# A change to a kernel

A Trainium2 kernel in Tile for eight cores. Each change is traced through the code before it is run; then its result is given, and at the end why.

## The inputs

From the reference program:

~~~python
kernel_name = 'mk_xattn_ffn_d1_seqx_r8_72af74'
~~~

The reference program's inputs, by name, type and shape, before any split over the cores:

~~~text
x: bfloat16 [4, 512, 128]
ctx_1024: bfloat16 [4, 77, 128]
L0_xattn_Wq: bfloat16 [128, 128]
L0_xattn_Wk: bfloat16 [128, 128]
L0_xattn_Wv: bfloat16 [128, 128]
L0_xattn_gru_wih: bfloat16 [384, 128]
L0_xattn_gru_whh: bfloat16 [384, 128]
L0_xattn_gru_bih: bfloat16 [384]
L0_xattn_gru_bhh: bfloat16 [384]
L0_xattn_slot_norm_w: bfloat16 [128]
L0_xattn_input_norm_w: bfloat16 [128]
L0_ffn_Wg: bfloat16 [128, 8]
L0_ffn_Wu: bfloat16 [8, 128, 256]
L0_ffn_Wd: bfloat16 [8, 256, 128]
L0_ffn_W1: bfloat16 [128, 256]
L0_ffn_W2: bfloat16 [256, 128]
~~~

## The kernel

This version passes the check below.

~~~python
import concourse.bass as bass
import concourse.tile as tile
from concourse import mybir
from concourse.libnrt import (
    PhysicalAddress,
    get_dma_mask_from_physical,
    logical_to_physical_core_id,
)
from concourse.masks import make_identity
F32 = mybir.dt.float32
BF = mybir.dt.bfloat16
ALU = mybir.AluOpType
ACTF = mybir.ActivationFunctionType
AX = mybir.AxisListType
ENG = mybir.EngineType
P = 128
D = 128
M = 77
H = 256
E = 8
SCALE = D ** -0.5
EPS_HI, EPS_LO = 9.98377799987793e-07, 1.622538547962904e-09
LN_SCALE = -0.5 * 4.852030263919617
LN_SET = "natural_log_exp_and_others"
TANH_SET = "exp_and_others"
GELU_SET = "gelu_and_others"
def input_shard_spec():
    return {
        "x": (("core_a", "core_b"), "hbm", None),
        "ctx_1024": (("core_a", "core_b"), None, None),
    }
def route(arm, rank, n, skew=False):
    base = arm.logical - arm.logical % 8
    dst = logical_to_physical_core_id(base + rank, arm.node_id_4, trn_type="TRN2")
    mask = get_dma_mask_from_physical(int(arm) % 128, dst)
    got = [e for e in range(16) if mask >> e & 1]
    got = got[-n:] if skew else got[:n]
    assert len(got) == n
    return PhysicalAddress.from_phys(dst).pnc, sum(1 << e for e in got)
def kernel(tc: tile.TileContext, ins: dict, outs: list) -> None:
    nc = tc.nc
    ins = {k: v[:] for k, v in ins.items()}
    x = ins["x"]
    ctx = ins["ctx_1024"]
    out = outs[0][:]
    V, S, G, T = nc.vector, nc.scalar, nc.gpsimd, nc.tensor
    from contextlib import ExitStack
    es = ExitStack()
    with es:
        es.enter_context(tc.manual_schedule(engines={ENG.PE, ENG.Activation, ENG.DVE, ENG.SP}))
        cst = es.enter_context(tc.sbuf_pool(name="cst", bufs=1))
        wk = es.enter_context(tc.sbuf_pool(name="wk", bufs=2))
        xt = cst.tile([P, 2, D], BF, name="xt")
        ctx_sb = cst.tile([M, D], BF, name="ctx_sb")
        wk_ = cst.tile([P, D], BF, name="wk_")
        wq_ = cst.tile([P, D], BF, name="wq_")
        wv_ = cst.tile([P, D], BF, name="wv_")
        wih = cst.tile([P, 3, D], BF, name="wih")
        whh = cst.tile([P, 3, D], BF, name="whh")
        brow = cst.tile([2, 3, D], BF, name="brow")
        bhn = cst.tile([P, 1], BF, name="bhn")
        wn0 = cst.tile([P, 1], BF, name="wn0")
        wn1 = cst.tile([P, 1], BF, name="wn1")
        wg = cst.tile([P, E], BF, name="wg")
        wu = cst.tile([P, E + 1, 2 * D], BF, name="wu")
        wd = cst.tile([P, E + 1, 2, D], BF, name="wd")
        nc.sync.dma_start(out=xt[:], in_=x[0].rearrange("(p u) d -> p u d", u=2))
        S.dma_start(out=wq_[:], in_=ins["L0_xattn_Wq"])
        nc.sync.dma_start(out=wk_[:], in_=ins["L0_xattn_Wk"])
        nc.sync.dma_start(out=wn1[:], in_=ins["L0_xattn_input_norm_w"].rearrange("(d o) -> d o", o=1))
        S.dma_start(out=ctx_sb[:], in_=ctx[0])
        nc.sync.dma_start(out=wih[:], in_=ins["L0_xattn_gru_wih"].rearrange("(c p) d -> p c d", p=P))
        nc.sync.dma_start(out=wn0[:], in_=ins["L0_xattn_slot_norm_w"].rearrange("(d o) -> d o", o=1))
        nc.sync.dma_start(out=wv_[:], in_=ins["L0_xattn_Wv"])
        nc.sync.dma_start(out=whh[:], in_=ins["L0_xattn_gru_whh"].rearrange("(c p) d -> p c d", p=P))
        nc.sync.dma_start(out=brow[0:1], in_=ins["L0_xattn_gru_bih"].rearrange("(o c d) -> o c d", o=1, c=3))
        nc.sync.dma_start(out=brow[1:2], in_=ins["L0_xattn_gru_bhh"].rearrange("(o c d) -> o c d", o=1, c=3))
        nc.sync.dma_start(out=bhn[:], in_=ins["L0_xattn_gru_bhh"][2 * D : 3 * D].rearrange("(d o) -> d o", o=1))
        nc.sync.dma_start(out=wg[:], in_=ins["L0_ffn_Wg"])
        def load_ffn():
            V.memset(wu[:, 0, 0:2], 0.0)
            for e in (slice(0, 3), slice(3, 6), slice(6, E)):
                nc.sync.dma_start(out=wu[:, e], in_=ins["L0_ffn_Wu"][e].rearrange("e d f -> d e f"))
            nc.sync.dma_start(out=wu[:, E], in_=ins["L0_ffn_W1"])
            for e in (slice(0, 3), slice(3, 6), slice(6, E)):
                nc.sync.dma_start(out=wd[:, e], in_=ins["L0_ffn_Wd"][e].rearrange("e (p c) d -> p e c d", c=2))
            nc.sync.dma_start(out=wd[:, E], in_=ins["L0_ffn_W2"].rearrange("(p c) d -> p c d", c=2))
        S.preload_act_table_set(LN_SET)
        idb = cst.tile([P, P], BF, name="idb")
        make_identity(nc, idb[:])
        every = [cst.tile([64, 8, 2, D], BF, name=f"every{t}") for t in range(2)]
        ones = cst.tile([P, P], BF, name="ones")
        V.memset(ones[:], 1.0)
        rcv = cst.tile([M, 6], F32, name="rcv")
        V.memset(rcv[:], 0.0)
        e1 = cst.tile([P, 2], F32, name="e1")
        V.memset(e1[:, 0:1], 1e-11)
        V.memset(e1[:, 1:2], 1e-5)
        eps6 = cst.tile([P, 1], F32, name="eps6")
        V.memset(eps6[:], 1e-6)
        lns = cst.tile([M, 1], F32, name="lns")
        V.memset(lns[:], LN_SCALE)
        invd = cst.tile([P, P], BF, name="invd")
        V.memset(invd[:], 1.0 / D)
        half = cst.tile([2, H], BF, name="half")
        V.memset(half[:], 0.5)
        onr = cst.tile([2, H], BF, name="onr")
        V.memset(onr[:], 1.0)
        cmat = cst.tile([P, P], BF, name="cmat")
        nhalf = cst.tile([P, 2], F32, name="nhalf")
        V.memset(nhalf[:], -0.5)
        epsr = cst.tile([1, P], F32, name="epsr")
        V.memset(epsr[:], 1.0)
        epl = cst.tile([2, M], BF, name="epl")
        V.memset(epl[:], EPS_LO)
        V.memset(epl[0:1], EPS_HI)
        eps2 = cst.tile([1, 2], F32, name="eps2")
        V.memset(eps2[:], 1e-6)
        epsd = cst.tile([2, D], BF, name="epsd")
        V.memset(epsd[:], 3.7103891372680664e-06)
        V.memset(epsd[0:1], 0.0031585693359375)
        snd = cst.tile([M, 6], F32, name="snd")
        for t in range(2):
            G.tensor_copy(every[t][0:1, 0, 0, 0:1], idb[0:1, 0:1])
            G.memset(every[t][:].rearrange("q r u d -> q (r u d)").bitcast(F32), 0.0)
        cc = es.enter_context(
            tc.collective(replica_groups=[list(range(8))], shared_outs=[rcv[:], every[0][:], every[1][:]], sems=9)
        )
        def swap(km, kz):
            n = 2
            for arm in tc.SwitchCoreId([ENG.Pool], n=512):
                pnc, mask = route(arm, (arm.logical % 8) ^ 1, n)
                for k in (km, kz):
                    cc.remote_dma(
                        rcv[:, k : k + 1], snd[:, k : k + 1], remote_sem=cc.sems[k],
                        pid=pnc, routing_id=arm.pa.rid, dma_engine_mask=mask,
                    )
            for k in (km, kz):
                cc.wait_inc(cc.sems[k], n, acquire=[rcv[:, k : k + 1]])
        gmat = cst.tile([P, M], BF, name="gmat")
        vw = cst.tile([M, 3 * D], BF, name="vw")
        whT = cst.tile([P, 3, D], BF, name="whT")
        wiT = cst.tile([P, 3, D], BF, name="wiT")
        bm = cst.tile([P, 3 * D], BF, name="bm")
        h16 = cst.tile([P, H], BF, name="h16")
        hhf = cst.tile([P, H], BF, name="hhf")
        xT = cst.tile([P, H], BF, name="xT")
        zh = cst.tile([P, H], BF, name="zh")
        p16 = cst.tile([P, H], BF, name="p16")
        rsc = cst.tile([M, 1], F32, name="rsc")
        rss = cst.tile([M, 1], F32, name="rss")
        ctxs = cst.tile([M, D], BF, name="ctxs")
        ctxT2 = cst.tile([P, M], BF, name="ctxT2")
        wgf = cst.tile([P, E], F32, name="wgf")
        bhh_n = cst.tile([P, 1], F32, name="bhh_n")
        sl = [slice(t * P, (t + 1) * P) for t in range(2)]
        def reorder(dst, src):
            V.tensor_copy(
                dst[:].rearrange("p (t u q) -> p u t q", t=2, u=2),
                src[:].rearrange("p (u t q) -> p u t q", t=2, u=2),
            )
        ps1_cm = tc.psum_pool(name="ps1", bufs=1)
        ps1 = ps1_cm.__enter__()
        def bank(tag, shape, dt=F32):
            return ps1.tile(shape, dt, name="ps_" + tag, tag=tag)
        wide = ones[:].rearrange("p (o d) -> p o d", o=1).broadcast_to([P, 4, P])
        def warm(n, cut=4):
            for k in range(n):
                m = cut if k == n - 1 else 4
                T.matmul(idle[:, 0:m], ones[:], wide[:, 0:m], start=True, stop=True)
        idle = bank("c", [P, 4, P])
        warm(6)
        ap = bank("r1", [P, D])
        T.matmul(ap[:], wk_[:], wq_[:], start=True, stop=True)
        st = cst.tile([P, 2, 6], F32, name="st")
        ag = cst.tile([P, 2, 2], F32, name="ag")
        for t in range(2):
            V.bn_stats(st[:, t], xt[:, t])
        for t in range(2):
            V.bn_aggr(ag[:, t], st[:, t])
        lva = cst.tile([P, 2, 2], F32, name="lva")
        vr = cst.tile([P, 2, 2], F32, name="vr")
        S.activation(lva[:, 0], ag[:, :, 1], ACTF.Ln, scale=1.0 + 1e-6, bias=e1[:, 0:1])
        S.activation(vr[:, 0], lva[:, 0], ACTF.Exp, scale=-0.5)
        aT = cst.tile([P, D], BF, name="aT")
        S.copy(aT[:], ap[:])
        wn1f = cst.tile([P, 1], F32, name="wn1f")
        ctp = bank("r0", [P, M], BF)
        T.transpose(ctp[:], ctx_sb[:], idb[0:M, 0:M])
        warm(1, cut=3)
        ctxT = cst.tile([P, M], BF, name="ctxT")
        V.tensor_copy(wn1f[:], wn1[:])
        sn = cst.tile([P, 2, D], BF, name="sn")
        snT = cst.tile([P, H], BF, name="snT")
        gp = bank("x0", [P, M])
        snp = bank("x1", [P, H], BF)
        for t in range(2):
            V.tensor_scalar(sn[:, t], xt[:, t], ag[:, t, 0:1], vr[:, 0, t : t + 1], ALU.subtract, ALU.mult)
        S.activation(ctxT[:], ctp[:], ACTF.Copy, scale=wn1f[:])
        T.transpose(snp[:, sl[0]], sn[:, 0], idb[:])
        T.matmul(gp[:], aT[:], ctxT[:], start=True, stop=True)
        T.transpose(snp[:, sl[1]], sn[:, 1], idb[:])
        V.tensor_copy(gmat[:], gp[:])
        V.tensor_scalar(
            snT[:].rearrange("p (t u q) -> p u t q", t=2, u=2),
            snp[:].rearrange("p (u t q) -> p u t q", t=2, u=2), wn0[:], None, ALU.mult,
        )
        wTp = bank("z", [P, 3, D], BF)
        for c in range(3):
            T.transpose(wTp[:, c], wih[:, c], idb[:])
        sraw = bank("s", [M, H])
        T.matmul(sraw[:], gmat[:], snT[:], start=True, stop=True)
        warm(1)
        h0 = cst.tile([P, 2, D], BF, name="h0")
        hp = bank("b", [P, H], BF)
        junk = wk.tile([M, D], F32, name="junk")
        cms = wk.tile([M, 1], F32, name="cms")
        lrc = wk.tile([M, 1], F32, name="lrc")
        S.activation(lva[:, 1], ag[:, :, 1], ACTF.Ln, bias=e1[:, 1:2])
        S.activation(vr[:, 1], lva[:, 1], ACTF.Exp, scale=-0.5)
        S.activation(junk[:], ctx_sb[:], ACTF.Square, accum_out=cms[:])
        S.activation(lrc[:], cms[:], ACTF.Ln, scale=1.0 / D, bias=eps6[0:M])
        S.activation(rss[:], lrc[:], ACTF.Exp, scale=-0.5, bias=lns[:])
        S.activation(wiT[:, 0:2], wTp[:, 0:2], ACTF.Copy, scale=0.5)
        S.copy(wiT[:, 2], wTp[:, 2])
        S.activation(rsc[:], lrc[:], ACTF.Exp, scale=-0.5)
        for t in range(2):
            V.tensor_scalar(h0[:, t], xt[:, t], ag[:, t, 0:1], vr[:, 1, t : t + 1], ALU.subtract, ALU.mult)
        bp = bank("r1", [P, 3 * D])
        T.matmul(bp[:], wv_[:], wiT[:].rearrange("p c d -> p (c d)"), start=True, stop=True)
        for it in range(3):
            last = it == 2
            km, kz = 2 * it, 2 * it + 1
            nmx = snd[:, km : km + 1]
            zz = snd[:, kz : kz + 1]
            ee = wk.tile([M, H], BF, name="ee")
            if it == 0:
                nm0 = wk.tile([M, 1], F32, name="nm0")
                V.tensor_reduce(nm0[:], sraw[:], AX.X, ALU.max, negate=True)
                V.tensor_scalar(nmx, nm0[:], rss[:], None, ALU.mult)
                V.tensor_copy(bm[:], bp[:])
                S.activation(ee[:], sraw[:], ACTF.Exp, bias=nmx, scale=rss[:], accum_out=zz)
            else:
                rsb = wk.tile([M, H], F32, name="rsb")
                ssn = wk.tile([M, H], F32, name="ssn")
                mx = wk.tile([M, 2], F32, name="mx")
                for t in range(2):
                    S.activation(msb[t][:], msb[t][:], ACTF.Ln)
                for t in range(2):
                    S.activation(rsb[:, sl[t]], msb[t][:], ACTF.Exp, scale=-0.5)
                    V.tensor_tensor_reduce(
                        ssn[:, sl[t]], sraw[:, sl[t]], rsb[:, sl[t]], 1.0, -3.0e38, ALU.mult, ALU.max, mx[:, t : t + 1]
                    )
                V.tensor_scalar(nmx, mx[:, 0:1], mx[:, 1:2], -1.0, ALU.max, ALU.mult)
                S.activation(ee[:], ssn[:], ACTF.Exp, bias=nmx, accum_out=zz)
            swap(km, kz)
            if it == 0:
                for t in range(2):
                    T.transpose(hp[:, sl[t]], h0[:, t], idb[:])
                wTp2 = bank("x0", [P, 3, D], BF)
                for c in range(3):
                    T.transpose(wTp2[:, c], whh[:, c], idb[:])
                warm(2)
                vp = bank("r0", [M, 3 * D])
                T.matmul(vp[:], ctxT[:], bm[:], start=True, stop=True)
            ff = wk.tile([M, 1], F32, name="ff")
            S.activation(ff[:], rcv[:, km : km + 1], ACTF.Exp, scale=-1.0, bias=nmx)
            if it == 0:
                reorder(h16, hp)
                S.activation(vw[:], vp[:], ACTF.Copy, scale=rsc[:])
            zhp = bank("z", [P, 2, H])
            zp, hnp = zhp[:, 0], zhp[:, 1]
            xps, rps = [None, None], [None, None]
            def reset_bias(t):
                rps[t] = bank(f"r{t}", [P, P])
                T.matmul(rps[t][:], brow[:, 0], half[:, 0:P], start=True, stop=False)
            def reset_state(t):
                T.matmul(rps[t][:], whT[:, 0], h16[:, sl[t]], start=False, stop=True)
            def new_bias(t):
                xps[t] = bank(f"x{t}", [P, P])
                T.matmul(xps[t][:], brow[0:1, 2], onr[0:1, 0:P], start=True, stop=True)
            def update_bias():
                T.matmul(zp, brow[:, 1], half[:], start=True, stop=True, skip_group_check=True)
            def update_state():
                T.matmul(zp, whT[:, 1], h16[:], start=False, stop=True, skip_group_check=True)
            def new_half():
                for t in range(2):
                    T.matmul(xps[t][:], idb[:], hns[:, sl[t]], start=False, stop=True, skip_group_check=True)
            def new_state():
                T.matmul(hnp, whT[:, 2], h16[:], start=it > 0, stop=True, skip_group_check=True)
            rpb = bank("b", [P, 2 * P])
            rp = rpb[:, 0:2]
            def sums_floor():
                T.matmul(rp, epsr[:], eps2[:], start=True, stop=True)
            if it == 0:
                update_bias()
                new_bias(1)
                reset_bias(1)
                sums_floor()
            else:
                new_state()
                update_bias()
                update_state()
                new_bias(0)
                new_bias(1)
                for t in range(2):
                    reset_bias(t)
                    reset_state(t)
                warm(4)
                sums_floor()
            hns = wk.tile([P, H], BF, name="hns")
            if it > 0:
                V.tensor_scalar(hhf[:], h16[:], 0.5, None, ALU.mult)
                V.tensor_scalar(hns[:], hnp, bhh_n[:], None, ALU.add)
            S.preload_act_table_set(GELU_SET if last else TANH_SET)
            zt = wk.tile([M, 1], F32, name="zt")
            V.scalar_tensor_tensor(zt[:], rcv[:, kz : kz + 1], ff[:], zz, ALU.mult, ALU.add)
            w16 = wk.tile([M, 1], BF, name="w16")
            with nc.allow_low_precision(reason="matmul operand"):
                V.reciprocal(w16[:], zt[:])
            if it == 0:
                V.tensor_scalar(whT[:], wTp2[:], 0.5, None, ALU.mult)
                load_ffn()
                V.tensor_scalar(bhh_n[:], bhn[:], 0.5, None, ALU.mult)
            for t in range(2):
                T.matmul(rp[:, t : t + 1], ee[:, sl[t]], w16[:], start=False, stop=True, skip_group_check=True)
            if it == 0:
                update_state()
                reset_state(1)
            else:
                warm(1)
            vwz = wk.tile([M, 3 * D], BF, name="vwz")
            if it > 0:
                V.tensor_scalar(vwz[:], vw[:], w16[:], None, ALU.mult)
            rr = wk.tile([P, 2], BF, name="rr")
            with nc.allow_low_precision(reason="matmul operand"):
                V.reciprocal(rr[:], rp)
            if it == 0:
                V.tensor_scalar(vwz[:], vw[:], w16[:], None, ALU.mult)
                V.tensor_scalar(ctxs[:], ctx_sb[:], rss[:], None, ALU.mult)
            rrb = [rpb[0:M, P : 2 * P], bank("s", [M, P])[:]]
            for t in range(2):
                T.matmul(rrb[t], rr[:, t : t + 1].broadcast_to([P, M]), idb[:], start=True, stop=True, skip_group_check=True)
            if it == 0:
                reset_bias(0)
                reset_state(0)
                new_state()
            else:
                warm(2, cut=3)
            pp = wk.tile([M, H], BF, name="pp")
            tr = wk.tile([P, H], BF, name="tr")
            t1 = wk.tile([P, H], BF, name="t1")
            nn = wk.tile([P, H], BF, name="nn")
            tz = wk.tile([P, H], BF, name="tz")
            def new_update(t):
                T.matmul(xps[t][:], vwz[:, 2 * D : 3 * D], pp[:, sl[t]], start=False, stop=True, skip_group_check=True)
            for t in range(2):
                V.tensor_tensor(pp[:, sl[t]], ee[:, sl[t]], rrb[t], ALU.mult)
                T.matmul(rps[t][:], vwz[:, 0:D], pp[:, sl[t]], start=False, stop=True, skip_group_check=True)
                if it > 0:
                    new_update(t)
            if it == 0:
                new_bias(0)
                for t in range(2):
                    new_update(t)
            if it == 0:
                V.tensor_scalar(hns[:], hnp, bhh_n[:], None, ALU.add)
            T.matmul(zp, vwz[:, D : 2 * D], pp[:], start=False, stop=True, skip_group_check=True)
            new_half()
            for t in range(2):
                S.activation(tr[:, sl[t]], rps[t][:], ACTF.Tanh)
                V.tensor_tensor(t1[:, sl[t]], tr[:, sl[t]], hns[:, sl[t]], ALU.mult)
            if it == 0:
                ctp2 = bank("r1", [P, M], BF)
                T.transpose(ctp2[:], ctxs[:], idb[0:M, 0:M])
                V.tensor_scalar(hhf[:], h16[:], 0.5, None, ALU.mult)
                V.tensor_scalar(ctxT2[:], ctp2[:], wn1f[:], None, ALU.mult)
            for t in range(2):
                T.matmul(xps[t][:], idb[:], t1[:, sl[t]], start=False, stop=True, skip_group_check=True)
            if last:
                x2t = [bank("s", [P, D]), bank("b", [P, D])]
                for t in range(2):
                    T.matmul(x2t[t][:], onr[:, 0:P], epsd[:], start=True, stop=False)
                for t in range(2):
                    T.matmul(x2t[t][:], xT[:, sl[t]], cmat[:], start=False, stop=False)
            if it == 0:
                gp2 = bank("r0", [P, M])
                T.matmul(gp2[:], aT[:], ctxT2[:], start=True, stop=True)
            if it == 1:
                xp = bank("r0", [P, H], BF)
                for t in range(2):
                    T.transpose(xp[:, sl[t]], xt[:, t], idb[:])
            if not last:
                msb = [bank("b", [M, P]), bank("r1", [M, P])]
                for t in range(2):
                    T.matmul(msb[t][:], epl[:], onr[:, 0:P], start=True, stop=False)
            if not last:
                warm(3)
            S.activation(tz[:], zp, ACTF.Tanh)
            for t in range(2):
                S.activation(nn[:, sl[t]], xps[t][:], ACTF.Tanh)
            zc = wk.tile([P, H], BF, name="zc")
            V.tensor_scalar(zc[:], tz[:], -0.5, 0.5, ALU.mult, ALU.add)
            if not last:
                V.scalar_tensor_tensor(zh[:], tz[:], 1.0, hhf[:], ALU.add, ALU.mult)
                S.preload_act_table_set(LN_SET)
                sq = wk.tile([P, H], BF, name="sq")
                sraw = bank("s", [M, H])
                V.tensor_tensor(p16[:, sl[0]], nn[:, sl[0]], zc[:, sl[0]], ALU.mult)
                V.tensor_tensor(p16[:, sl[1]], nn[:, sl[1]], zc[:, sl[1]], ALU.mult)
                for t in range(2):
                    V.tensor_tensor(h16[:, sl[t]], p16[:, sl[t]], zh[:, sl[t]], ALU.add)
                for t in range(2):
                    V.tensor_tensor(sq[:, sl[t]], h16[:, sl[t]], h16[:, sl[t]], ALU.mult)
                    T.matmul(msb[t][:], invd[:, 0:M], sq[:, sl[t]], start=False, stop=True)
                if it == 0:
                    V.tensor_scalar(gmat[:], gp2[:], wn0[:], None, ALU.mult)
                T.matmul(sraw[:], gmat[:], h16[:], start=True, stop=True)
                if it == 1:
                    reorder(xT, xp)
                if it == 0:
                    V.tensor_scalar(cmat[:], idb[:], 1.0 / D, None, ALU.subtract)
                    V.tensor_copy(wgf[:], wg[:])
        y16 = [cst.tile([P, D], BF, name=f"y16_{t}") for t in range(2)]
        xh16 = cst.tile([P, H], BF, name="xh16")
        x2f = cst.tile([P, H], F32, name="x2f")
        sq2 = cst.tile([P, D], BF, name="sq2")
        vs2 = cst.tile([P, 2], F32, name="vs2")
        rs2 = cst.tile([P, 2], F32, name="rs2")
        rs16 = cst.tile([P, 2], BF, name="rs16")
        cw = cst.tile([P, 2, E], F32, name="cw")
        x2c = [bank("r0", [P, P]), bank("r1", [P, P])]
        def center(t, src, done=False):
            T.matmul(x2t[t][:], src[:, sl[t]], cmat[:], start=False, stop=done)
            T.matmul(x2c[t][:], cmat[:], src[:, sl[t]], start=False, stop=done)
        for t in range(2):
            T.matmul(x2c[t][:], cmat[:], xT[:, sl[t]], start=True, stop=False)
        for t in range(2):
            V.scalar_tensor_tensor(zh[:, sl[t]], tz[:, sl[t]], 1.0, hhf[:, sl[t]], ALU.add, ALU.mult)
            V.tensor_tensor(p16[:, sl[t]], nn[:, sl[t]], zc[:, sl[t]], ALU.mult)
            center(t, zh)
            center(t, p16, done=True)
        warm(1)
        for t in range(2):
            S.activation(sq2[:], x2t[t][:], ACTF.Square, scale=D ** -0.5, accum_out=vs2[:, t : t + 1])
            G.tensor_tensor(rs16[:, t : t + 1], vs2[:, t : t + 1], nhalf[:, 0:1], ALU.pow)
        for t in range(2):
            V.tensor_copy(x2f[:, sl[t]], x2c[t][:])
        lg = [bank("z", [P, E]), bank("s", [P, E])]
        m8 = cst.tile([P, 2, 8], F32, name="m8")
        ms = cst.tile([P, 2], F32, name="ms")
        ga = cst.tile([P, 2, E], F32, name="ga")
        th = cst.tile([P, 2, E], F32, name="th")
        mk = cst.tile([P, 2, E], F32, name="mk")
        rb2 = [bank("x0", [P, P]), bank("x1", [P, P])]
        for t in range(2):
            T.matmul(lg[t][:], x2f[:, sl[t]], wgf[:], start=True, stop=True)
            T.matmul(rb2[t][:], rs16[:, t : t + 1].broadcast_to([P, P]), idb[:], start=True, stop=True)
            if t == 0:
                warm(1)
        hl = cst.tile([P, H], BF, name="hl")
        res = cst.tile([P, H], BF, name="res")
        V.tensor_tensor(hl[:], p16[:], zh[:], ALU.add)
        V.tensor_tensor(res[:], hl[:], xT[:], ALU.add)
        def norm(t):
            V.tensor_tensor(xh16[:, sl[t]], x2f[:, sl[t]], rb2[t][:], ALU.mult)
        def middle(t):
            V.tensor_scalar(ms[:, t : t + 1], m8[:, t, 0:1], m8[:, t, 1:2], -0.5, ALU.add, ALU.mult)
        V.max(m8[:, 0], lg[0][:])
        norm(0)
        V.max(m8[:, 1], lg[1][:])
        middle(0)
        norm(1)
        middle(1)
        V.tensor_copy(rs2[:], rs16[:])
        for t in range(2):
            V.tensor_scalar(ga[:, t], lg[t][:], ms[:, t : t + 1], rs2[:, t : t + 1], ALU.add, ALU.mult)
        for t in range(2):
            V.tensor_scalar(mk[:, t], lg[t][:], m8[:, t, 1:2], 0.5, ALU.is_ge, ALU.mult)
        ps1_cm.__exit__(None, None, None)
        groups = [
            [(0, E)], [(0, 0), (0, 1)], [(0, 2), (1, E)], [(0, 3), (0, 4)], [(0, 5), (0, 6)],
            [(0, 7), (1, 0)], [(1, 1), (1, 2)], [(1, 3), (1, 4)], [(1, 5), (1, 6)], [(1, 7)],
        ]
        with (
            tc.psum_pool(name="ps6", bufs=1, reuse_waits="tile") as ps6,
            tc.psum_pool(name="ps4", bufs=3, reuse_waits="tile") as ps4,
            tc.psum_pool(name="ps5", bufs=4, reuse_waits="tile") as ps5,
        ):
            accs = [[None, None], [None, None]]
            def sum_tile():
                return wk.tile([P, D], F32, name="acc", bufs=24)
            quad = wk.tile([P, 2, D], BF, name="quad")
            extra = sum_tile()
            pairs = ((0, 3), (0, 5), (1, 1), (1, 3), (1, 5))
            ges, wys, late = {}, {}, []
            total = ps6.tile([P, D], F32, name="total")
            def up(g):
                n = len(groups[g])
                hp = ps4.tile([P, 4, P], F32, name="hpre")
                for i, (t, e) in enumerate(groups[g]):
                    for c in range(2):
                        T.matmul(hp[:, 2 * i + c], wu[:, e, c::2], xh16[:, sl[t]], start=True, stop=True)
                ge = wk.tile([P, 4, P], BF, name="ge", bufs=5)
                S.activation(ge[:, 0 : 2 * n], hp[:, 0 : 2 * n], ACTF.Gelu)
                ges[g] = ge
            def into(yp, g, i, e, start, stop):
                for c in range(2):
                    T.matmul(yp, ges[g][:, 2 * i + c], wd[:, e, c], start=start and c == 0, stop=stop and c == 1)
            def down(g):
                t0, e0 = groups[g][0]
                paired = (t0, e0) in pairs
                spare = g + 2 >= len(groups)
                if spare:
                    y2 = ps4.tile([P, 4, P], F32, name="hpre")
                elif paired:
                    y2 = ps5.tile([P, 2, D], F32, name="yp")
                for i, (t, e) in enumerate(groups[g]):
                    if e == E:
                        yp = total[:] if t == 1 else ps5.tile([P, D], F32, name="yp")[:]
                        into(yp, g, i, e, True, False)
                        T.matmul(yp, res[:, sl[t]], idb[:], start=False, stop=True)
                        if t == 0:
                            accs[t][0] = sum_tile()[:]
                            V.tensor_copy(accs[t][0], yp)
                        continue
                    yp = y2[:, i] if paired or spare else ps5.tile([P, D], F32, name="yp")[:]
                    into(yp, g, i, e, True, True)
                    if paired:
                        continue
                    k = 0
                    src, dst = accs[t][k], sum_tile()[:]
                    accs[t][k] = dst
                    if src is None:
                        late.append((dst, yp, cw[:, t, e : e + 1]))
                    else:
                        V.scalar_tensor_tensor(dst, yp, cw[:, t, e : e + 1], src, ALU.mult, ALU.add)
                if paired:
                    wy = wk.tile([P, 2, D], BF, name=f"wy{t0}", bufs=3)
                    if (t0, e0) == (1, 5):
                        for i in range(2):
                            S.activation(wy[:, i], y2[:, i], ACTF.Copy, scale=cw[:, 1, e0 + i : e0 + i + 1])
                    else:
                        V.tensor_tensor(
                            wy[:], y2[:],
                            cw[:, t0, e0 : e0 + 2].rearrange("p (e o) -> p e o", o=1).broadcast_to([P, 2, D]), ALU.mult,
                        )
                    wys[g] = wy
                    if (t0, e0) == (0, 5):
                        V.tensor_tensor(quad[:], wys[g - 1][:], wys[g][:], ALU.add)
                        G.tensor_tensor(extra[:], quad[:, 0], quad[:, 1], ALU.add)
            def add_pair(g):
                if g in wys and groups[g][0][0] == 1:
                    for i in range(2):
                        T.matmul(total[:], idb[:], wys[g][:, i], start=False, stop=True, skip_group_check=True)
            def finish():
                for arm in tc.SwitchCoreId([ENG.Pool], n=512):
                    me = arm.logical % 8
                    pnc, mask = route(arm, 0, 8, skew=me % 2 == 1)
                    for t in range(2):
                        for u in range(2):
                            cc.remote_dma(
                                every[t][:, me, u], y16[t][u * 64 : u * 64 + 64],
                                remote_sem=cc.sems[6 + t + (t == 1 and me >= 4)],
                                pid=pnc, routing_id=arm.pa.rid, dma_engine_mask=mask,
                            )
                    if me == 0:
                        cc.wait_inc(cc.sems[6], 128, acquire=[every[0][:]])
                        for k in range(2):
                            cc.wait_inc(cc.sems[7 + k], 64, acquire=[every[1][:, 4 * k : 4 * k + 4]])
                od = out.rearrange("b (h t q u) d -> q (b h) t (u d)", h=2, t=2, u=2)
                nc.sync.dma_start(out=od[:, :, 0], in_=every[0][:].rearrange("q r u d -> q r (u d)"))
                for k in range(2):
                    r = slice(4 * k, 4 * k + 4)
                    nc.sync.dma_start(out=od[:, r, 1], in_=every[1][:, r].rearrange("q r u d -> q r (u d)"))
            up(0)
            up(1)
            up(2)
            S.activation(th[:], ga[:], ACTF.Tanh)
            V.scalar_tensor_tensor(cw[:], th[:], 1.0, mk[:], ALU.add, ALU.mult)
            for g in range(len(groups)):
                if g + 3 < len(groups):
                    up(g + 3)
                down(g)
                if g == 6:
                    V.tensor_tensor(y16[0][:], extra[:], accs[0][0], ALU.add)
                if g == 7:
                    for dst, yp, w in late:
                        S.activation(dst, yp, ACTF.Copy, scale=w)
            for g in range(len(groups)):
                add_pair(g)
            V.tensor_tensor(y16[1][:], accs[1][0], total[:], ALU.add)
            finish()
~~~

## The check

Each version is built for the chip and then run in the instruction-level simulator with its race detector on. The run must end, and the outputs must be finite and agree with the reference within bounds. A version can fail by a data race, a semaphore race, a deadlock, NaN or inf, wrong values, a read of memory that it has not written, or a refusal by the build. The simulator fills memory that was never written with NaN and refuses most reads of bytes that still belong to an earlier tile. Tile gives a tile its slot at its first write; tiles of one tag take their slots in the order in which the code first writes them, while other ready work may be reordered; a deadlock over slots is found when the kernel is built.

## Change 1, to the kernel above

~~~diff
--- before.py
+++ after.py
@@ -124,7 +124,7 @@
             G.tensor_copy(every[t][0:1, 0, 0, 0:1], idb[0:1, 0:1])
             G.memset(every[t][:].rearrange("q r u d -> q (r u d)").bitcast(F32), 0.0)
         cc = es.enter_context(
-            tc.collective(replica_groups=[list(range(8))], shared_outs=[rcv[:], every[0][:], every[1][:]], sems=9)
+            tc.collective(replica_groups=[list(range(8))], shared_outs=[rcv[:], every[0][:], every[1][:]], sems=5)
         )
         def swap(km, kz):
             n = 2
@@ -132,11 +132,11 @@
                 pnc, mask = route(arm, (arm.logical % 8) ^ 1, n)
                 for k in (km, kz):
                     cc.remote_dma(
-                        rcv[:, k : k + 1], snd[:, k : k + 1], remote_sem=cc.sems[k],
+                        rcv[:, k : k + 1], snd[:, k : k + 1], remote_sem=cc.sems[k % 2],
                         pid=pnc, routing_id=arm.pa.rid, dma_engine_mask=mask,
                     )
             for k in (km, kz):
-                cc.wait_inc(cc.sems[k], n, acquire=[rcv[:, k : k + 1]])
+                cc.wait_inc(cc.sems[k % 2], n, acquire=[rcv[:, k : k + 1]])
         gmat = cst.tile([P, M], BF, name="gmat")
         vw = cst.tile([M, 3 * D], BF, name="vw")
         whT = cst.tile([P, 3, D], BF, name="whT")
@@ -561,13 +561,13 @@
                         for u in range(2):
                             cc.remote_dma(
                                 every[t][:, me, u], y16[t][u * 64 : u * 64 + 64],
-                                remote_sem=cc.sems[6 + t + (t == 1 and me >= 4)],
+                                remote_sem=cc.sems[2 + t + (t == 1 and me >= 4)],
                                 pid=pnc, routing_id=arm.pa.rid, dma_engine_mask=mask,
                             )
                     if me == 0:
-                        cc.wait_inc(cc.sems[6], 128, acquire=[every[0][:]])
+                        cc.wait_inc(cc.sems[2], 128, acquire=[every[0][:]])
                         for k in range(2):
-                            cc.wait_inc(cc.sems[7 + k], 64, acquire=[every[1][:, 4 * k : 4 * k + 4]])
+                            cc.wait_inc(cc.sems[3 + k], 64, acquire=[every[1][:, 4 * k : 4 * k + 4]])
                 od = out.rearrange("b (h t q u) d -> q (b h) t (u d)", h=2, t=2, u=2)
                 nc.sync.dma_start(out=od[:, :, 0], in_=every[0][:].rearrange("q r u d -> q r (u d)"))
                 for k in range(2):
~~~

### Trace

1. Diff in order. Hunk 1: `sems=9` becomes `sems=5` in `tc.collective`. Hunk 2: in `swap`, `remote_sem=cc.sems[k]` and `cc.wait_inc(cc.sems[k], n, ...)` both become `cc.sems[k % 2]`; the `rcv` and `snd` columns stay at k. Hunk 3: in `finish`, the three gather semaphores move from 6, 7, 8 to 2, 3, 4 on both sender and waiter.

2. Index range. `swap` uses k = 0..5, so k % 2 is 0 or 1. In `finish`, `2 + t + (t == 1 and me >= 4)` gives 2 for t = 0, 3 for t = 1 with me < 4, and 4 for t = 1 with me >= 4. The highest index is 4 and five semaphores exist, so nothing is out of range. No gather semaphore coincides with 0 or 1.

3. Gather counts. On sems[2], eight senders each issue two DMAs (u = 0, 1) with an 8-engine mask: 8 * 2 * 8 = 128, matching the wait of 128. On sems[3], four senders give 4 * 2 * 8 = 64, and sems[4] likewise. Each of the three is waited on once, by me == 0. The renumbering is consistent with the waits.

4. Swap counts. `n = 2`, and `route` returns a mask of exactly two engines, so one column's transfer adds 2 at the partner. In trip 0, k = 0 uses sem 0 and k = 1 uses sem 1. In trip 1, k = 2 uses sem 0 and k = 3 uses sem 1. In trip 2, k = 4 uses sem 0 and k = 5 uses sem 1. Before the change each of the six semaphores received one transfer and served one wait. Now sems 0 and 1 each receive three transfers, 6 increments in all, and serve three waits.

5. Does something keep the partner's trip 1 increment away from this core's trip 0 wait? Take cores A and B = A ^ 1. In trip 0, A issues its send to B and then waits on sem 0. B's trip 1 send reads `snd[:, 2:3]`, written through `nmx`, and that depends on B's trip 0 softmax, through `ff[:]` reading `rcv[:, km : km + 1]` at B. So B's trip 1 send follows the arrival of A's trip 0 send at B.

6. For its data, A's trip 0 send depends only on A's own `snd` columns. It does not depend on A having received anything, nor on A's wait. The chain is therefore A send 0 -> B wait 0 -> B send 1 -> A's sem 0, and A's wait 0 is not on it. A's Pool may reach or pass its trip 0 wait late, while B has already gone on.

7. Does B's program order cover the gap? B issues send 0 before send 1, but B's wait in trip 0 is for A's data, not for completion of B's own outgoing transfer. The DMA page of the Trainium skill says that issue order does not give completion order, and that engines finish independently. With two engines e1 and e2, sem 0 at A may be raised by e1 for trip 0 and by e1 for trip 1 while e2 of trip 0 is still outstanding. The value is then 2, and the wait for 2 would pass with part of `rcv[:, 0:1]` not landed.

8. That is the hazard which the same skill page describes for two in-flight DMAs sharing one semaphore: an early completion of the later one fills the count of the earlier, and one semaphore per in-flight slot is needed. Strongly ordered increments order one engine's own writes only. The same gap exists on sem 1 for k = 1 and 3, and again between trips 1 and 2.

9. Could the data itself collide? `rcv` and `snd` still use columns 0..5 separately, so no column is overwritten. Two trips of skew cannot build up either: B's trip 2 send needs A's trip 1 send, which follows A's trip 0 wait. The overlap is limited to adjacent trips, which is enough for step 7. Totals do reach 2, 4 and 6, so under cumulative counting no wait starves.

10. Weighing: the gather is sound and nothing is refused by index or shape. Sems 0 and 1 carry increments of the next trip that are unordered with the present trip's wait, on every pair of cores. Ordinary timing would probably give right numbers, but the detector judges ordering. A semaphore race at the first reuse is the forecast.

Verdict before the run: it fails with a semaphore race (chance of passing: 10 in 100).

### Result

The version failed with a semaphore race.

~~~text
concourse.bass_interp.WorkerRaceCondition: Worker process crashed during simulation: 1 (exit code 1), 2 (exit code 1), 3 (exit code 1), 5 (exit code 1), 6 (exit code 1), 7 (exit code 1), 8 (exit code 1)
Worker 1 raised bass_rust.SemaphoreRace: core 1 (I-1425) increments semaphore 101:collective_0_88 from 2 to 4 and is ordered neither after Activation (I-11022)'s wait for it >= 2 nor after core 1 (I-274) (incremented it to 2), which that wait counted: on hardware it may land first and be what that wait saw instead.
(The other workers' errors are in this exception's `raised`, and on stderr.)
~~~

## Trying a fix

Step 6 found it: core 1's I-1425 raises semaphore 101 from 2 to 4 without order after Activation's wait for 2, likely `ff`'s, or after I-274. A repair must leave one full trip between reuses; alternating per trip, with both columns counted together, keeps `sems=5`.

~~~diff
--- before.py
+++ after.py
@@ -133,9 +133,8 @@
                 for k in (km, kz):
                     cc.remote_dma(
-                        rcv[:, k : k + 1], snd[:, k : k + 1], remote_sem=cc.sems[k % 2],
+                        rcv[:, k : k + 1], snd[:, k : k + 1], remote_sem=cc.sems[km // 2 % 2],
                         pid=pnc, routing_id=arm.pa.rid, dma_engine_mask=mask,
                     )
-            for k in (km, kz):
-                cc.wait_inc(cc.sems[k % 2], n, acquire=[rcv[:, k : k + 1]])
+            cc.wait_inc(cc.sems[km // 2 % 2], 2 * n, acquire=[rcv[:, km : kz + 1]])
         gmat = cst.tile([P, M], BF, name="gmat")
         vw = cst.tile([M, 3 * D], BF, name="vw")
~~~

Trips 0 and 2 share slot 0, and trip 1 has slot 1. The partner's trip 2 send needs this core's trip 1 data, computed from `ff` and `zt` after their trip 0 waits, so reuse is ordered. Each trip adds 2 * 2 = 4, and the joint wait counts all 4, so neither column can stand in for the other. The remaining risk is how the wider `acquire` is tracked; it resembles the waits in `finish`. Chance of passing: 91 in 100.

The patched version passed the check.

The run confirms that slots 0 and 1, alternating per trip, are ordered under the detector; the patched version was not run on a chip. It cures the fault and keeps `sems=5`. Its price is a wider wait: `ff` now also waits for column `kz`. The cause's "must leave one full trip between reuses" is too strong: a separate slot per trip leaves nothing to order, and a signal from the receiver after its wait, for which the partner's next send waits, would also order it. A Pool wait with `block_collective=True` before a core's own next sends would not: the partner's trip 1 send needs only this core's trip 0 send, which comes before that wait.

## Why change 1 failed

An increment that a wait for at least a count did not count is safe if it is ordered after that wait, or after the increments the wait counted. The message states this rule. Before the change, each of the six swap semaphores had one transfer and one count, so no later increment existed. After it, the partner's trip 1 send follows the arrival of this core's trip 0 data, but this core sent that data without waiting for the partner's. So nothing orders the partner's trip 1 increment after this core's trip 0 wait, or after the partner's own trip 0 increments. On a chip no harm is shown by these runs.

The trace in hindsight. Steps 4 to 8 decided it. Step 9 holds the repair: the partner's trip 2 send follows this core's trip 0 readers, so two alternating slots suffice if both columns of a trip are counted as one total of 4.

Step 5 is false in "and then waits on sem 0": this `wait_inc`, without `block_collective=True`, executes nothing and holds no engine. Step 6 is false in "A's Pool may reach or pass its trip 0 wait late": the waiter is Activation. The gap found there stands.

Step 9's open "under cumulative counting" is settled by `from 2 to 4`. The e1/e2 split of step 7 was not shown by a run; the message reports one increment of 2. Step 3 is loose in "waited on once, by me == 0": that arm declares the counts, and the output DMAs after the join wait for them.

To carry over. When remote transfers of successive loop trips are folded onto one semaphore, check that each later increment is ordered after the earlier trip's wait at the receiver, or after the increments which that wait counted; data that the partner sent without first reading the sender's earlier transfer does not show, on its arrival, that this transfer has landed.
